# A change to a kernel

A Trainium2 kernel in Tile. Each change is traced through the code before it is run; then its result is given, and at the end why.

## The inputs

The reference program's inputs, by name, type and shape:

~~~text
x: float32 [32, 128, 2048]
cond_128: float32 [32, 128]
fside_S_0: float32 [128]
L0_cond_W0: float32 [128, 128]
L0_cond_b0: float32 [128]
L0_cond_W1: float32 [128, 128]
L0_cond_b1: float32 [128]
L0_cond_W2: float32 [128, 8]
L0_cond_b2: float32 [8]
L0_cond_weight: float32 [8, 128, 128, 1]
L0_cond_bias_k: float32 [8, 128]
L0_ffn_W: float32 [2048, 2048]
L0_ffn_bias: float32 [2048]
L0_ffn_A: float32 [16, 16, 2048]
L0_ffn_Bf: float32 [16, 2048, 16]
L0_ffn_coeffs: float32 [16]
L0_ffn_scales: float32 [16]
L1_cond_weight: float32 [128, 32, 9]
L1_cond_c_weight: float32 [128, 128]
L1_ffn_up: float32 [16, 128, 512]
L1_ffn_down: float32 [16, 512, 128]
L1_ffn_perm: int32 [2048]
~~~

## The kernel

This version passes the check below. Parts that the changes do not touch are left out, as marked.

~~~python
from contextlib import ExitStack
import concourse.bass as bass
import concourse.tile as tile
from concourse import mybir
from concourse.masks import make_identity
from concourse._compat import with_exitstack
FP = mybir.dt.float32
I32 = mybir.dt.int32
AF = mybir.ActivationFunctionType
ALU = mybir.AluOpType
AX = mybir.AxisListType
PSUM = bass.MemoryType.PSUM
DRAM = bass.MemoryType.DRAM
P = 128
B = 32
L = 2048
QW = 512
KEXP = 8
GR = 4
GC = 32
TAPS = 9
NPH = 4
NK = 4
NM = QW // NK
NQ = QW // 2
NCH = L // P
NH = 16
MC = 4
GB = 4
NG = B // GB
GT = GB * P
SLOTS = 26
SMALLS = (
    ("cond", B), ("W0", P), ("b0", 1), ("W1", P), ("b1", 1), ("W2", KEXP), ("b2", KEXP),
    ("bias_k", KEXP), ("cw", GR * P), ("fside", GR),
)
ROUNDS = ("P1", "P2", "P6", "P7", "P5", "P3", "P4")
PAIRS = {
    "P1": (0, 1, 2, 3), "P2": (0, 1, 2, 3), "P6": (0, 1, 2, 3), "P7": (0, 1, 2, 3),
    "P5": (0, 1, 2, 3), "P3": (0, 1, 2, 3), "P4": (0,),
}
MORE = {"P6": (1,), "P7": (1, 2, 3), "P3": (1, 2, 3)}
MIXES = {
    "P1": (0, 0, 0, 0, 0, 0, 2, 5),
    "P2": (0, 2, 2, 2, 2, 2, 2, 2),
    "P6": (0, 2, 1, 2, 2, 2, 2, 2),
    "P7": (0, 2, 1, 2, 1, 2, 2, 1),
    "P5": (0, 0, 0, 1, 1, 2, 2, 2),
    "P3": (0, 2, 1, 2, 1, 2, 2, 1),
    "P4": (0,) * 8,
}
ENDS = ("P1", "P4")
EARLY = 2
@with_exitstack
def adaln_ffn_kernel(
    ctx: ExitStack,
    tc: tile.TileContext,
    x: bass.AP,
    xT: bass.AP,
    smalls: bass.AP,
    mixT: bass.AP,
    WT: bass.AP,
    fbias: bass.AP,
    A: bass.AP,
    BfT: bass.AP,
    coeffs: bass.AP,
    toep: bass.AP,
    ffw: bass.AP,
    perm: bass.AP,
    out: bass.AP,
):
    nc = tc.nc
    dram = ctx.enter_context(tc.tile_pool(name="dram", bufs=1, space=DRAM))
    const = ctx.enter_context(tc.tile_pool(name="const", bufs=1))
    agp = ctx.enter_context(tc.tile_pool(name="agp", bufs=2))
    big = ctx.enter_context(tc.tile_pool(name="big", bufs=SLOTS))
    psum = ctx.enter_context(tc.tile_pool(name="psum", bufs=1, space=PSUM))
    banks = [psum.tile([P, QW], FP, name=f"bank{i}", tag=f"bank{i}") for i in range(8)]
    def slot(name, shape=(P, L)):
        return big.tile(list(shape), FP, name=name, tag="s")
    def bank():
        return banks.pop(0)
    def done(*ps):
        banks.extend(ps)
    def halves(t):
        return [t[:, r * NQ : (r + 1) * NQ] for r in range(2)]
    def scratch(name, shape=(P, L)):
        return dram.tile(list(shape), FP, name=name, tag=name)
    hx_d = [scratch(f"hx_d{g}", (L, 2, GT)) for g in range(NG)]
    wb_d = {
        (kh, oh, kc): scratch(f"wb_d{kh}{oh}{kc}")
        for kh in range(2) for oh in range(2) for kc in range(4)
    }
    t2_d = {kc: scratch(f"t2_d{kc}") for kc in range(4)}
    w1_d = scratch("w1_d", (1, L))
    red_d = scratch("red_d", (P, L // GC))
    tw_d = scratch("tw_d")
    te_d = scratch("te_d", (P, KEXP * P))
    ag_d = [scratch(f"ag_d{i}") for i in range(B // NCH)]
# ... lines 100 to 104 left out
    mix = const.tile([P, KEXP, P], FP, name="mix", tag="mix")
    att_bc = const.tile([P, B * KEXP], FP, name="att_bc", tag="att_bc")
    aggb = const.tile([P, B], FP, name="aggb", tag="aggb")
    ctxb = const.tile([P, GR, B], FP, name="ctxb", tag="ctxb")
    ctx34 = const.tile([P, GR, B], FP, name="ctx34", tag="ctx34")
    pos = const.tile([P, NH], I32, name="pos", tag="pos")
    row = const.tile([P, NH], I32, name="row", tag="row")
    orow = const.tile([P, NG, NH], I32, name="orow", tag="orow")
    wsc = const.tile([P, 2], FP, name="wsc", tag="wsc")
    cs = const.tile([P, 4], FP, name="cs", tag="cs")
    a_sb = [slot(f"a_sb{h}", (P, 4, 2, 2, P)) for h in range(2)]
    bf_sb = [slot(f"bf_sb{h}", (P, 2, 2, QW)) for h in range(2)]
    def a_load(h, k0, k1):
        nc.sync.dma_start(
            a_sb[h][:, k0:k1].rearrange("p k c t i -> p (k c t i)"),
            A[:, (4 * h + k0) * QW : (4 * h + k1) * QW],
        )
    def a_scale(h, k0, k1):
        for c in range(2):
            cols = a_sb[h][:, k0:k1, c]
            nc.vector.tensor_scalar(cols, cols, wsc[:, c : c + 1], None, ALU.mult)
    def b_load(h, q, o0=0, n=QW, eng=nc.sync):
        eng.dma_start(bf_sb[h][:, q, :, o0 : o0 + n], BfT[:, 2 * h + q, :, o0 : o0 + n])
    def warm_up():
        t = slot("warm", (P, QW))
        nc.vector.memset(t, 0.0)
        pw = bank()
        for n in (QW, QW, NQ):
            nc.tensor.matmul(pw[:, 0:n], lhsT=t[:, 0:P], rhs=t[:, 0:n], start=True, stop=True)
        done(pw)
    wsum = slot("wsum", (P, 2, 2, QW))
    def w_load(kh, oh, kc):
        t = slot(f"w_{kh}{oh}{kc}", (P, 2, 2, QW))
        nc.sync.dma_start(t.rearrange("p k o c -> p (k o c)"), WT[kh, oh, kc])
        return t
    def w_store(k, t, eng=nc.gpsimd):
        eng.dma_start(wb_d[k], t.rearrange("p k o c -> p (k o c)"))
    def w_make(k, t, between=lambda: None):
        kh, oh, kc = k
        for oi in range(2):
            for ki in range(2):
                pw = bank()
                n = QW // 2 if k == (0, 0, 0) and oi == 0 else QW
                for o0 in range(0, QW, n):
                    for c in range(2):
                        nc.tensor.matmul(
                            pw[:, o0 : o0 + n], lhsT=a_sb[kh][:, kc, c, ki],
                            rhs=bf_sb[oh][:, oi, c, o0 : o0 + n], start=(c == 0), stop=(c == 1),
                        )
                nc.vector.tensor_tensor(t[:, ki, oi], pw, t[:, ki, oi], ALU.add)
                done(pw)
                between()
        w_store(k, t)
    def a_combine(kh, tt):
        s = slot(f"sa_{kh}", (P, 4, 4, P))
        x11, x12, x21, x22 = (a_sb[kh][:, :, c, ki] for ki in range(2) for c in range(2))
        tt(s[:, 0], x21, x22, ALU.add)
        tt(s[:, 1], s[:, 0], x11, ALU.subtract)
        tt(s[:, 2], x11, x21, ALU.subtract)
        tt(s[:, 3], x12, s[:, 1], ALU.subtract)
        return {
            "P1": x11, "P2": x12, "P3": s[:, 3], "P4": x22,
            "P5": s[:, 0], "P6": s[:, 1], "P7": s[:, 2],
        }
    def b_combine(oh, tt):
        t = slot(f"tb_{oh}", (P, 4, QW))
        b11, b12, b21, b22 = (bf_sb[oh][:, oi, c] for c in range(2) for oi in range(2))
        parts = [
            (t[:, 0], b12, b11), (t[:, 1], b22, t[:, 0]), (t[:, 2], b22, b12), (t[:, 3], b21, t[:, 1])
        ]
        def part():
            if parts:
                tt(*parts.pop(0), ALU.subtract)
        return part, {
            "P1": b11, "P2": b21, "P3": b22, "P4": t[:, 3],
            "P5": t[:, 0], "P6": t[:, 1], "P7": t[:, 2],
        }
    def w_make_two(ks, ts, sa, tb):
        pxs, pys, pzs = ([bank() for _ in ks] for _ in range(3))
        def product(n, ps, first, last, ki, oi):
            for (_, _, kc), p, t in zip(ks, ps, ts):
                nc.tensor.matmul(
                    p, lhsT=sa[n][:, kc], rhs=tb[n], start=first, stop=last, skip_group_check=True
                )
                nc.vector.tensor_tensor(t[:, ki, oi], p, t[:, ki, oi], ALU.add)
        product("P1", pxs, True, False, 0, 0)
        product("P2", pzs, True, True, 0, 0)
        done(*pzs)
        product("P6", pxs, False, False, 0, 1)
        product("P5", pys, True, False, 1, 1)
        product("P7", pxs, False, False, 1, 1)
        product("P3", pys, False, True, 0, 1)
        done(*pys)
        product("P4", pxs, False, True, 1, 0)
# ... lines 199 to 201 left out
    def row_sums(oh, t):
        for ki in range(2):
            nc.vector.tensor_tensor(wsum[:, oh], wsum[:, oh], t[:, ki], ALU.add)
    def inner_weights(name, ts, between=lambda kc: None):
        t1, t2, t4 = (slot(f"{name}_t{k}", (P, 4, QW)) for k in (1, 2, 4))
        tt = nc.gpsimd.tensor_tensor
        for kc, t in enumerate(ts):
            between(kc)
            b11, b12, b21, b22 = (t[:, ki, oi] for ki in range(2) for oi in range(2))
            tt(t1[:, kc], b12, b11, ALU.subtract)
            tt(t2[:, kc], b22, t1[:, kc], ALU.subtract)
# ... lines 213 to 215 left out
        return {
            "t4": t4,
            "P1": [t[:, 0, 0] for t in ts], "P2": [t[:, 1, 0] for t in ts],
            "P3": [t[:, 1, 1] for t in ts], "P7": [t[:, 0, 1] for t in ts],
            "P4": [t4[:, kc] for kc in range(4)], "P5": [t1[:, kc] for kc in range(4)],
            "P6": [t2[:, kc] for kc in range(4)],
        }
    def x_load(g, tp, kh):
        t = slot(f"xt_{g}{tp}{kh}", (P, 2, 2, QW))
        nc.sync.dma_start(t.rearrange("p k s c -> p (k s c)"), xT[g, tp, kh])
        return t
    def part_load(n, g, shape=(P, 2, 2, QW)):
        t = slot(f"{n}_{g}", shape)
        nc.sync.dma_start(t.rearrange("p k s c -> p (k s c)"), part_d[n, g])
        return t
    def part_store(n, g, t, eng=nc.gpsimd):
        eng.dma_start(part_d[n, g], t.rearrange("p k s c -> p (k s c)"))
    def pieces(out, a, b, op):
        for i in range(2):
            for j in range(2):
                nc.gpsimd.tensor_tensor(out[:, i, j], a[:, i, j], b[:, i, j], op)
    def outer_sums(g, ts):
        b, a, c = ts
        pieces(b, b, a, ALU.add)
        if g < EARLY:
            part_store("s1", g, b)
        pieces(a, b, c, ALU.subtract)
        part_store("s2", g, a)
        return a
    def x_loads(r, g):
        if g < EARLY and r in ("P6", "P5"):
            return [part_load("s2" if r == "P6" else "s1", g)]
        return {
            "P1": lambda: [x_load(g, 0, 0)],
            "P2": lambda: [x_load(g, 0, 1)],
            "P6": lambda: [x_load(g, 1, 0), x_load(g, 1, 1), x_load(g, 0, 0)],
            "P7": lambda: [x_load(g, 0, 0), x_load(g, 1, 0)],
            "P5": lambda: [x_load(g, 1, 0), x_load(g, 1, 1)],
            "P4": lambda: [x_load(g, 1, 1)],
            "P3": lambda: [x_load(g, 0, 1), part_load("s2", g)],
        }[r]()
    def x_combine(r, g, ts):
        a = ts[0]
        tt = nc.gpsimd.tensor_tensor
        if r == "P6" and len(ts) > 1:
            a = outer_sums(g, ts)
        if r in ("P7", "P5", "P3") and len(ts) > 1:
            pieces(a, a, ts[1], ALU.add if r == "P5" else ALU.subtract)
        xa[steps.index((r, g))] = a
        s = ss[steps.index((r, g))] = slot(f"s_{r}{g}", (P, 4, QW))
# ... lines 266 to 270 left out
        return {
            "P1": a11, "P2": a12, "P3": s[:, 3], "P4": a22,
            "P5": s[:, 0], "P6": s[:, 1], "P7": s[:, 2],
        }
    xa, ss = {}, {}
    ADDED = {
        "P1": [(None, "p1")],
        "P2": [("p1", "c00")],
        "P6": [("p1", "u1")],
        "P7": [("u1", "u2")],
        "P5": [("u1", "u3"), ("u2", "c11")],
        "P4": [("u2", "c10")],
        "P3": [("u3", "c01")],
    }
    def multiply(r, g, lhs, rhs, olds, between):
        px, py, pz = bank(), bank(), bank()
        accs = olds if olds[0] is not None else [slot(f"m_{r}{g}", (P, 2, 2, QW))]
        fresh = set()
        def add(si, oi, ps):
            for acc in accs:
                to = acc[:, si, oi]
                if olds[0] is not None or (si, oi) in fresh:
                    nc.vector.tensor_tensor(to, ps, to, ALU.add)
                else:
                    nc.scalar.copy(to, ps)
            fresh.add((si, oi))
        def product(k, ps, first, last):
            for kc in range(4):
                nc.tensor.matmul(
                    ps, lhsT=lhs[k][:, bass.ts(kc, P)], rhs=rhs[k][kc],
                    start=first and kc == 0, stop=last and kc == 3, skip_group_check=True,
                )
# ... lines 303 to 314 left out
        between(3)
        product("P7", px, False, False)
        add(1, 1, px)
        between(4)
        product("P3", py, False, True)
        add(0, 1, py)
        done(py)
# ... lines 322 to 324 left out
        done(px)
        for (_, new), acc in zip(ADDED[r], accs):
            part_store(new, g, acc, nc.sync)
    def third_weights(name, rhs):
        others, quarters = [], []
        for i, k in enumerate(("P2", "P4")):
            t = slot(f"{name}_q{i}", (P, 4, 2, NQ))
            q = {"P1": [], "P2": [], "P3": [], "P4": [], "P5": [], "P6": [], "P7": []}
            for kc in range(2):
                (r11, r12), (r21, r22) = (halves(rhs[k][2 * h + kc]) for h in range(2))
# ... lines 335 to 353 left out
    def in_pair(r, g):
        return g // 2 in PAIRS[r]
    rest = []
    def third_inputs(i, eng, later=False):
# ... lines 358 to 362 left out
        rest.append((t[:, 0], x21, x22, ALU.add))
        rest.append((t[:, 1], t[:, 0], x11, ALU.subtract))
        if not later:
            sums_rest(eng, 2)
        rest.append((t[:, 2], x11, x21, ALU.subtract))
        rest.append((t[:, 3], x12, t[:, 1], ALU.subtract))
        if eng is nc.gpsimd:
            sums_rest(eng)
        return {
            "P1": x11, "P2": x12, "P3": t[:, 3], "P4": x22,
            "P5": t[:, 0], "P6": t[:, 1], "P7": t[:, 2],
        }
    def sums_rest(eng, n=4):
        for _ in range(min(n, len(rest))):
            eng.tensor_tensor(*rest.pop(0))
    def more_weights(name, rhs):
        quarters, ops = [], []
        for i, k in enumerate(("P3", "P7")):
            t = slot(f"{name}_v{i}", (P, 4, 2, NQ))
            q = {"P1": [], "P2": [], "P3": [], "P4": [], "P5": [], "P6": [], "P7": []}
            for kc in range(2):
                (r11, r12), (r21, r22) = (halves(rhs[k][2 * h + kc]) for h in range(2))
                for n, r in zip(q, (r11, r21, r22, t[:, 3, kc], t[:, 0, kc], t[:, 1, kc], t[:, 2, kc])):
                    q[n].append(r)
                ops += [
                    (t[:, 0, kc], r12, r11), (t[:, 1, kc], r22, t[:, 0, kc]),
                    (t[:, 2, kc], r22, r12), (t[:, 3, kc], r21, t[:, 1, kc]),
                ]
            quarters.append(q)
        for op in ops[:8]:
            nc.gpsimd.tensor_tensor(*op, ALU.subtract)
        return quarters, ops[8:]
    def more_inputs(i):
        (x11, x12), (x21, x22) = (
            [ss[n][:, 2:4, h * NQ : (h + 1) * NQ] for h in range(2)] for n in (i, i + 1)
        )
        tt = nc.gpsimd.tensor_tensor
        t = slot(f"sv_{i}", (P, 4, 2, NQ))
        tt(t[:, 0], x21, x22, ALU.add)
        tt(t[:, 1], t[:, 0], x11, ALU.subtract)
        tt(t[:, 2], x11, x21, ALU.subtract)
        tt(t[:, 3], x12, t[:, 1], ALU.subtract)
        return {
            "P1": x11, "P2": x12, "P3": t[:, 3], "P4": x22,
            "P5": t[:, 0], "P6": t[:, 1], "P7": t[:, 2],
        }
    def in_more(r, g):
        return g // 2 in MORE.get(r, ())
    def multiply_more(r, g, lhs, rhs, accs, between, families):
        px, py = bank(), bank()
        if g % 2 == 0:
            both = [accs]
            held.extend((both, {}, {}))
        both, *sums = held
        if g % 2:
            both.append(accs)
        def add(ps, *to):
            for si, oi in to:
                for acc in accs:
                    nc.vector.tensor_tensor(acc[:, si, oi], ps, acc[:, si, oi], ALU.add)
        def product(k, ps, first, last):
            for kc in range(4):
                nc.tensor.matmul(
                    ps, lhsT=lhs[k][:, bass.ts(kc, P)], rhs=rhs[k][kc],
                    start=first and kc == 0, stop=last and kc == 3, skip_group_check=True,
                )
        def quarter(n, k):
            quarters, x = families[n]
            qs = sums[n]
            if k in ("P1", "P5", "P2"):
                qs[k] = bank()
            ps = qs[{"P6": "P1", "P7": "P1", "P4": "P1", "P3": "P5"}.get(k, k)]
            first, last = k in ("P1", "P2", "P5"), k in ("P2", "P3", "P4")
            for i, out in enumerate(halves(ps)):
                for kc in range(2):
                    nc.tensor.matmul(
                        out, lhsT=x[k][:, 1 - i if n else i, bass.ts(kc, P)],
                        rhs=quarters[i][k][kc],
                        start=first and i == 0 and kc == 0, stop=last and i == 1 and kc == 1,
                        skip_group_check=True,
                    )
            b, h = {
                "P1": (0, 0), "P2": (0, 0), "P6": (0, 1), "P5": (1, 1), "P7": (1, 1),
                "P3": (0, 1), "P4": (1, 0),
            }[k]
            cols = slice(h * NQ, (h + 1) * NQ)
            for acc in both[b]:
                part = acc[:, :, n, cols]
                nc.vector.tensor_tensor(
                    part, ps.rearrange("p (s n) -> p s n", s=2), part, ALU.add
                )
                if n:
                    part = acc[:, 1, 0, cols]
                    nc.vector.tensor_tensor(part, ps[:, NQ : 2 * NQ], part, ALU.add)
            if last:
                done(ps)
        def quarters_of(*nks):
            if g % 2:
                for n, k in nks:
                    quarter(n, k)
        product("P1", px, True, False)
        add(px, (0, 0))
        between(0)
        quarters_of((0, "P6"), (0, "P5"))
        if g % 2:
            sums_rest(nc.vector)
        product("P5", py, True, True)
        add(py, (1, 1), (0, 1))
        done(py)
        between(1)
        quarters_of((1, "P6"), (0, "P7"))
        product("P6", px, False, True)
        add(px, (0, 1), (1, 1), (1, 0))
        done(px)
        between(2)
        if g % 2 == 0:
            quarter(0, "P1")
            quarter(0, "P2")
            between(3)
            quarter(1, "P1")
            between(4)
            quarter(1, "P2")
            between(5)
            return
        quarters_of((1, "P5"), (0, "P3"))
        between(3)
        quarters_of((1, "P7"), (0, "P4"))
        between(4)
        quarters_of((1, "P3"))
        between(5)
        quarters_of((1, "P4"))
        held.clear()
        for b, accs in enumerate(both):
            for (_, new), acc in zip(ADDED[r], accs):
                part_store(new, g - 1 + b, acc, nc.sync)
    def multiply_third(r, g, lhs, rhs, olds, between, quarters, sq):
        px, py = bank(), bank()
        accs = olds if olds[0] is not None else [slot(f"m_{r}{g}", (P, 2, 2, QW))]
        fresh = set()
        if sq:
            both = [held.pop(), accs]
        def add(si, oi, ps):
            for acc in accs:
                to = acc[:, si, oi]
                if olds[0] is not None or (si, oi) in fresh:
                    nc.vector.tensor_tensor(to, ps, to, ALU.add)
                else:
                    nc.scalar.copy(to, ps)
            fresh.add((si, oi))
        def product(k, ps, first, last):
            for kc in range(4):
                nc.tensor.matmul(
                    ps, lhsT=lhs[k][:, bass.ts(kc, P)], rhs=rhs[k][kc],
                    start=first and kc == 0, stop=last and kc == 3, skip_group_check=True,
                )
        def quarter(k, to):
            if k in ("P1", "P5", "P2"):
                qs[k] = bank()
            ps = qs[{"P6": "P1", "P7": "P1", "P4": "P1", "P3": "P5"}.get(k, k)]
            first, last = k in ("P1", "P2", "P5"), k in ("P2", "P3", "P4")
            for i, out in enumerate(halves(ps)):
                for kc in range(2):
                    nc.tensor.matmul(
                        out, lhsT=sq[k][:, i, bass.ts(kc, P)], rhs=quarters[i][k][kc],
                        start=first and i == 0 and kc == 0, stop=last and i == 1 and kc == 1,
                        skip_group_check=True,
                    )
            b, h = to
            for acc in both[b]:
                part = acc[:, :, 0, h * NQ : (h + 1) * NQ]
                nc.vector.tensor_tensor(
                    part, ps.rearrange("p (s n) -> p s n", s=2), part, ALU.add
                )
            if last:
                done(ps)
        qs = {}
        turns = [
            (("P1", (0, 0)), ("P2", (0, 0))), (("P6", (0, 1)), ("P5", (1, 1))),
            (("P7", (1, 1)), ("P3", (0, 1))), (("P4", (1, 0)),),
        ]
        def turn(n, now):
            if sq and now:
                for k, to in turns[n]:
                    quarter(k, to)
        early = r not in ENDS
        product("P1", px, True, False)
        add(0, 0, px)
        between(0)
        turn(0, early)
        if sq:
            sums_rest(nc.vector)
        product("P5", py, True, False)
        add(1, 1, py)
        between(1)
        turn(1, early)
        product("P6", px, False, False)
        add(0, 1, px)
        between(2)
        turn(2, early)
        product("P3", py, False, True)
        add(0, 1, py)
        done(py)
        between(3)
        turn(3, early)
        product("P7", px, False, True)
        add(1, 1, px)
        add(1, 0, px)
        done(px)
        turn(0, not early)
        between(4)
        turn(1, not early)
        turn(2, not early)
        between(5)
        turn(3, not early)
        if not sq:
            held.append(accs)
            return
        for b, accs in enumerate(both):
            for (_, new), acc in zip(ADDED[r], accs):
                part_store(new, g - 1 + b, acc, nc.scalar if (r, g) == ("P1", 5) else nc.sync)
    held = []
    def outer_weights(r, kc):
        def get(d):
            t = slot(f"wo_{r}{kc}", (P, 2, 2, QW))
            nc.sync.dma_start(t.rearrange("p k o c -> p (k o c)"), d)
            return t
        def w(kh, oh):
            return wb_d[kh, oh, kc]
        srcs = {
            "P6": [w(1, 1), w(0, 1), w(0, 0)],
            "P7": [w(1, 1), w(0, 1)],
            "P5": [w(0, 1), w(0, 0)],
            "P4": [w(1, 0), t2_d[kc]],
            "P3": [w(1, 1)],
        }[r]
        ts = [get(d) for d in srcs]
        def combine():
            if len(ts) > 1:
                pieces(ts[0], ts[0], ts[1], ALU.subtract)
            if len(ts) > 2:
                pieces(ts[0], ts[0], ts[2], ALU.add)
                nc.gpsimd.dma_start(t2_d[kc], ts[0].rearrange("p k o c -> p (k o c)"))
            return ts[0]
        return combine
    ags = {}
    late, ins, pms, xgs, x1ts, va, vb, hts, open_ = {}, {}, {}, {}, {}, {}, {}, {}, {}
    def mixed_kernel(b, ks):
        if ks[0] == 0:
            ags[b] = agp.tile([P, P], FP, name=f"ags_{b}", tag="ag")
        ag = ags[b]
        for k in ks:
            att = att_bc[:, b * KEXP + k : b * KEXP + k + 1]
            if k == 0:
                nc.vector.tensor_scalar(ag, mix[:, 0], att, None, ALU.mult)
            else:
                nc.vector.scalar_tensor_tensor(ag, mix[:, k], att, ag, ALU.mult, ALU.add)
        if ks[-1] == KEXP - 1:
            nc.scalar.dma_start(ag_d[b // NCH][:, bass.ts(b % NCH, P)], ags.pop(b))
    def mix_loads(b):
        g, tp, s = b // GB, b % GB // 2, b % 2
        ag = agp.tile([P, P], FP, name=f"agl_{b}", tag="ag")
        nc.sync.dma_start(ag, ag_d[b // NCH][:, bass.ts(b % NCH, P)])
        u = slot(f"u_{b}", (P, NPH, QW))
        for oh in range(2):
            nc.sync.dma_start(
                u[:, 2 * oh : 2 * oh + 2].rearrange("p o c -> p (o c)"),
                part_d[f"c{tp}{oh}", g][:, s * 1024 : (s + 1) * 1024],
            )
        xt = slot(f"x_{b}", (P, NPH, QW))
        nc.sync.dma_start(xt.rearrange("p f n -> p (f n)"), x[b])
        ins[b] = u, xt, ag
    def mix_bias(b):
        xt = ins[b][1]
        for f in range(NPH):
            nc.gpsimd.tensor_tensor(xt[:, f], xt[:, f], late["fb"][:, f], ALU.add)
    def mix_begin(b):
        pms[b] = [bank() for f in range(NPH)]
        for f, pm in enumerate(pms[b]):
            nc.scalar.mul(pm, late["w1"][:, f], aggb[:, b : b + 1])
    def mix_work(b):
        u, xt, ag = ins.pop(b)
        c, j = divmod(b, 2)
        if j == 0:
            xgs[c] = [slot(f"xg_{c}_{i}", (P, 2, 2, QW)) for i in range(2)]
        for f, pm in enumerate(pms.pop(b)):
            nc.tensor.matmul(
                pm, lhsT=ag, rhs=u[:, f], start=False, stop=True, skip_group_check=True
# ... lines 650 to 656 left out
    def store(c, o, h, t):
        g, j = c // 2, c % 2
        nc.sync.dma_start(
            hx_d[g][:, o, j * 2 * P : (j + 1) * 2 * P].rearrange(
                "(p h s) t -> p h s t", h=2, s=2 * NM // GC
            )[:, h],
            t.rearrange("p k s j r c -> p (k s) (j r c)"),
        )
    def rows_tile(name):
        return slot(name, (P, 2, NM // GC, 2, GR, GC))
    def rows(t, k, i, v):
        for r in range(2):
            nc.vector.transpose(
                t[:, k, :, :, 2 * i + r].rearrange("p s j c -> p j s c"),
                v[:, r].rearrange("p j (s c) -> p j s c", c=GC),
            )
    def residual_rows(c, j, h):
# ... lines 674 to 683 left out
        if j == 1:
            store(c, 1, h, x1ts.pop((c, h)))
    def conv_inputs(c, i, part):
        xg = xgs[c][i].rearrange("p r j n -> p (r j) n")
# ... lines 688 to 692 left out
        if part < 2:
# ... lines 694 to 703 left out
            if part == 0:
# ... lines 705 to 707 left out
                stt(v[2], o1, 2.0, e1, ALU.mult, ALU.add)
            else:
                tt(v[1], e0, o0, ALU.subtract)
                stt(v[3], o1, -2.0, e1, ALU.mult, ALU.add)
        else:
            v0, v5 = (vb[c][:, i, q].rearrange("p (r m) -> p r m", r=4) for q in range(2))
            stt(v0, d[1], -5.0, d[3], ALU.mult, ALU.add)
# ... lines 715 to 718 left out
    def conv_product(ps, k, i, v, first, last):
        for r, (out, rhs) in enumerate(zip(halves(ps), halves(v))):
            w = late["tw"][:, k - 1] if 1 <= k <= 4 else late["te"][:, k // 5]
            nc.tensor.matmul(
                out, lhsT=w[:, 2 * i + r], rhs=rhs,
                start=first and r == 0, stop=last and r == 1, skip_group_check=True,
            )
    def biased(out, ps, c, i, bias, scale):
        for r in range(2):
            for j in range(2):
                part = slice((2 * r + j) * NM, (2 * r + j + 1) * NM)
                b = 2 * c + j
                nc.scalar.activation(
                    out[:, part], ps[:, part], AF.Identity,
                    bias=bias[:, 2 * i + r, b : b + 1], scale=scale,
                )
    def conv_tile(n):
        return late["cv"][:, n]
    def conv_begin(c, i):
        px, py = bank(), bank()
        v = va[c, i]
        conv_product(px, 1, i, v[:, 0], True, False)
        conv_product(py, 3, i, v[:, 2], True, False)
        q, s = conv_tile(0), conv_tile(1)
        biased(q, px, c, i, ctxb, 2.0)
        nc.scalar.mul(s, py, 2.0)
        open_[c, i] = px, py, q, s
    def conv_middle(c, i):
        px, py, q, s = open_[c, i]
        v = va[c, i]
        conv_product(px, 2, i, v[:, 1], False, False)
        conv_product(py, 4, i, v[:, 3], False, True)
        r = conv_tile(2)
        biased(r, py, c, i, ctxb, 2.0)
        nc.vector.tensor_tensor(q, q, px, ALU.subtract)
        nc.vector.tensor_tensor(s, s, py, ALU.subtract)
        nc.vector.tensor_tensor(v[:, 2], px, r, ALU.add)
        done(py)
        open_[c, i] = px, q, s, r
    def conv_end(c, i):
        px, q, s, r = open_.pop((c, i))
        y = va[c, i]
        pd = bank()
# ... lines 762 to 770 left out
    def conv_rows(c, i):
        if i == 0:
            hts[c] = [rows_tile(f"ht_{c}{h}") for h in range(2)]
        y = va.pop((c, i))
        for k in (1, 2, 3, 0):
            rows(hts[c][k // 2], k % 2, i, y[:, k].rearrange("p (r j m) -> p r j m", r=2, j=2))
        if i == 1:
            for h, t in enumerate(hts.pop(c)):
                store(c, 0, h, t)
    def stage(k, f):
        for c in range(B // 2):
            n = k - (8 * c - 21)
            if -2 <= n <= 9:
                f(c, n)
    def stage_first(c, n):
        if n in (-2, 1):
            mix_loads(2 * c + (n == 1))
        if n in (-1, 2):
            mix_bias(2 * c + (n == 2))
    def stage_second(c, n):
        if n in (6, 9):
            conv_middle(c, int(n == 9))
        if n in (5, 8):
            conv_inputs(c, int(n == 8), 1)
        if n in (0, 2):
            mix_begin(2 * c + n // 2)
    def stage_third(k):
        stage(k, third_products)
        stage(k, third_rest)
    def third_products(c, n):
        if n in (5, 8):
            conv_begin(c, int(n == 8))
        if n in (6, 9):
            conv_end(c, int(n == 9))
        if n in (0, 2):
            mix_work(2 * c + n // 2)
    def third_rest(c, n):
        if n in (6, 9):
            conv_rows(c, int(n == 9))
        if n == 3:
            residual_rows(c, 0, 0)
            residual_rows(c, 0, 1)
        if n in (4, 5, 7, 8):
            conv_inputs(c, int(n > 5), 2 * (n in (5, 8)))
        if n in (4, 5):
            residual_rows(c, 1, n - 4)
        if n == 8:
            xgs.pop(c)
    ws = []
    t_ring, gl_ring = [], []
    def rings():
        for i in range(3):
            t = slot(f"t_{i}", (P, 2, 2, GT))
            t_ring.extend(t[:, j] for j in range(2))
        for i in range(2):
            t = slot(f"gl_{i}", (P, MC, GT))
            gl_ring.extend(t[:, m] for m in range(MC))
    def gather(g, h, t):
        nc.gpsimd.indirect_dma_start(
            out=t.rearrange("p k t -> p (k t)"), out_offset=None,
            in_=hx_d[g].rearrange("l k t -> l (k t)"),
            in_offset=bass.IndirectOffsetOnAxis(ap=row[:, h : h + 1], axis=0),
        )
    def gather_two(k):
        for i in range(2):
            ts[k + i] = t_ring.pop(0)
            gather(*heads[k + i], ts[k + i])
    def ffn_up(g, h, t):
        gl = [gl_ring.pop(0) for m in range(MC)]
        w = ws[h // 2][:, h % 2]
        for m in range(MC):
            pu = bank()
            nc.tensor.matmul(
                pu, lhsT=w[:, m * P : (m + 1) * P], rhs=t[:, 0], start=True, stop=True
            )
            nc.scalar.activation(gl[m], pu, AF.Gelu)
            done(pu)
        return gl
    def ffn_down(g, h, gl, t):
        pd = bank()
        w = ws[h // 2][:, h % 2]
        for m in range(MC):
# ... lines 853 to 855 left out
            )
        gl_ring.extend(gl)
        nc.vector.tensor_tensor(t[:, 1], pd, t[:, 1], ALU.add)
        done(pd)
        nc.gpsimd.indirect_dma_start(
            out=out, out_offset=bass.IndirectOffsetOnAxis(ap=orow[:, g, h : h + 1], axis=0),
            in_=t[:, 1], in_offset=None,
        )
        t_ring.append(t)
    def pair(k):
        t = slot(f"ws{k}", (P, 2, 8 * P))
        nc.sync.dma_start(t.rearrange("p h w -> p (h w)"), ffw[k])
        ws.append(t)
    def late_loads():
        late["cv"] = slot("cv", (P, NPH, QW))
        late["tw"] = slot("tw_l", (P, 4, GR, P))
        nc.sync.dma_start(late["tw"].rearrange("p k r c -> p (k r c)"), tw_d)
        late["w1"] = slot("w1", (P, NPH, QW))
        nc.sync.dma_start(late["w1"].rearrange("p f n -> p (f n)"), w1_d.to_broadcast([P, L]))
        late["fb"] = slot("fb", (P, NPH, QW))
        nc.sync.dma_start(
            late["fb"].rearrange("p f n -> p (f n)"), fbias.to_broadcast([P, L])
        )
    def small():
        sm = slot("small")
        used = [0]
        def take(rows, cols):
            used[0] += cols
            return sm[0:rows, used[0] - cols : used[0]]
# ... lines 885 to 911 left out
        nc.vector.tensor_reduce(mx, lg, AX.X, ALU.max)
        nc.vector.tensor_scalar(lg, lg, mx, None, ALU.subtract)
        nc.scalar.activation(ex, lg, AF.Exp)
        nc.vector.tensor_reduce(su, ex, AX.X, ALU.add)
        nc.vector.reciprocal(rs, su)
        nc.vector.tensor_scalar(att, ex, rs, None, ALU.mult)
        nc.vector.tensor_tensor(
            adiag.rearrange("b (c k) -> b c k", k=KEXP),
# ... lines 920 to 933 left out
        col, line = take(GC, 4 * 16), take(GC, 4 * 16)
# ... lines 935 to 976 left out
        nc.vector.tensor_scalar(
            orow[:, 0], pos, 0x1FC, None, ALU.bitwise_and
        )
        yield
        nc.vector.tensor_scalar(orow[:, 1], pos, 9, None, ALU.logical_shift_right)
        nc.vector.tensor_tensor(row, row, orow[:, 0], ALU.add)
        yield
        nc.vector.tensor_tensor(row, row, orow[:, 1], ALU.add)
        for g in range(NG):
            nc.vector.tensor_scalar(orow[:, g], pos, g * L, None, ALU.add)
            if g % 2 == 1:
                yield
        ab = att_bc.rearrange("p (b k) -> p b k", k=KEXP)
        nc.vector.tensor_scalar(aggb, ab[:, :, 0], bk[:, 0:1], None, ALU.mult)
        for k in range(1, KEXP):
            nc.vector.scalar_tensor_tensor(
# ... lines 993 to 996 left out
        for r in range(GR):
# ... lines 998 to 1000 left out
            )
            nc.vector.tensor_scalar(ctxb[:, r], p4[:, :B], fb[:, r : r + 1], None, ALU.add)
            done(p4)
            if r % 2 == 1:
                yield
        nc.vector.tensor_scalar(ctx34, ctxb, 0.75, None, ALU.mult)
        yield
    ctx.enter_context(tc.manual_schedule())
    made = []
    blocks = [
        (kh, oh, kc) for kh, oh in ((0, 0), (0, 1), (1, 1), (1, 0)) for kc in range(4)
    ]
    steps = [(r, g) for r in ROUNDS for g in range(NG)]
    warm_up()
    nc.scalar.dma_start(cs, coeffs)
    nc.vector.tensor_tensor(wsc, cs[:, 0:2], cs[:, 2:4], ALU.mult)
    a_load(0, 0, 1)
    a_scale(0, 0, 1)
    b_load(0, 0, 0, QW // 2, nc.scalar)
    b_load(0, 0, QW // 2, QW // 2)
    b_load(0, 1)
    a_load(0, 1, 4)
    a_scale(0, 1, 4)
    wt = {k: w_load(*k) for k in blocks[0:2]}
    for q in range(2):
        b_load(1, q)
    wt[blocks[2]] = w_load(*blocks[2])
    xs = {0: [x_load(0, 0, 0)]}
    wt[blocks[3]] = w_load(*blocks[3])
    for k in blocks[4:6]:
        wt[k] = w_load(*k)
    nc.gpsimd.memset(wsum, 0.0)
    lhs, sa, tb = {}, {}, {}
    sa[0] = a_combine(0, nc.gpsimd.tensor_tensor)
    first = [wt.pop(k) for k in blocks[0:4]]
    part, tb[1] = b_combine(1, nc.vector.tensor_tensor)
    def make_first(kc):
        t = first[kc]
        if kc == 3:
            w_make(blocks[kc], t, part)
        else:
            w_make(blocks[kc], t)
        made.append(blocks[kc])
        if kc == 2:
            lhs[0] = x_combine(*steps[0], xs.pop(0))
        nc.gpsimd.tensor_tensor(wsum[:, 0, 1], wsum[:, 0, 1], t[:, 0, 1], ALU.add)
    rhs = inner_weights("P1", first, make_first)
    a_load(1, 0, 4)
    unsummed, unsummed_first = [], list(first)
    olds = {}
    chain = small()
    nxt, waiting, ts, quarter_ops, more_ops = {}, {}, {}, [], []
    mixes = [(b, k) for b in range(B) for k in range(KEXP)]
    heads = [(g, h) for g in range(NG) for h in range(NH)]
    def olds_load(i):
        r, g = steps[i]
        olds[i] = [old and part_load(old, g) for old, _ in ADDED[r]]
    for i, (r, g) in enumerate(steps):
        ri = i // NG
        last_round = ri + 1 == len(ROUNDS)
        if i + 1 < len(steps):
            if i + 1 not in xs:
                xs[i + 1] = x_loads(*steps[i + 1])
            if not last_round:
                lhs[i + 1] = x_combine(*steps[i + 1], xs.pop(i + 1))
                if g == 2 * PAIRS[r][0]:
                    quarters, quarter_ops = third_weights(r, rhs)
                if in_pair(r, g) and g % 2 == 0 and g > 0:
                    if r != "P6":
                        sq = third_inputs(i, nc.gpsimd)
                    elif in_more(r, g):
                        sq = third_inputs(i, nc.vector, True)
                if in_more(r, g) and g % 2 == 0:
                    sv = more_inputs(i)
                if r in MORE and g == 2 * MORE[r][0] - 1:
                    more, more_ops = more_weights(r, rhs)
        if i == 0:
            olds_load(0)
        if i + 1 < len(steps) and not last_round and i != NG - 1:
            olds_load(i + 1)
        ahead = i + 2 < len(steps) and ri > 0 and not last_round
        if ahead and steps[i + 2][0] != "P6":
            xs[i + 2] = x_loads(*steps[i + 2])
        if g == NG - (1 if ri else 2) and ri < len(ROUNDS) - 1:
            nxt = inner_weights(ROUNDS[ri + 1], [nxt[kc] for kc in range(4)])
        if ri == 0:
            ks = blocks[4 + 2 * g : 6 + 2 * g]
            if ks:
                two = [wt.pop(k) for k in ks]
                w_make_two(ks, two, sa[ks[0][0]], tb[ks[0][1]])
                made.extend(ks)
                if g == 1:
                    a_scale(1, 0, 4)
                    sa[1] = a_combine(1, nc.gpsimd.tensor_tensor)
                if g == 3:
                    part, tb[0] = b_combine(0, nc.gpsimd.tensor_tensor)
                    for _ in range(4):
                        part()
                for k, t in zip(ks, two):
                    unsummed.append((k[1], t))
                    if k[:2] == (1, 0):
                        nxt[k[2]] = t
        elif ri + 1 < len(ROUNDS):
            for k, combine in waiting.items():
                nxt[k] = combine()
            waiting = {}
            if 2 <= g < 6:
                waiting[g - 2] = outer_weights(ROUNDS[ri + 1], g - 2)
        if last_round and g == 0:
            quarters, quarter_ops = third_weights(r, rhs)
            late_loads()
        if last_round and g == 2:
            late["te"] = mix.rearrange("p (k r) c -> p k r c", k=2)
            nc.sync.dma_start(mix.rearrange("p k c -> p (k c)"), te_d)
        k0 = 3 * (g - NG)
        if last_round:
            stage(k0, stage_first)
        k_early = g if r == "P2" else -1
        if 0 <= k_early < EARLY:
            early_x = [x_load(k_early, *k) for k in ((1, 0), (1, 1), (0, 0))]
        def between(j):
            if j == 3 and 0 <= k_early < EARLY:
                outer_sums(k_early, early_x)
            b = (ri - 1) * (NG - 2) + g + 1 if ri > 0 else g - (NG - 2)
            if j < 4:
                for _ in range(MIXES[r][g]):
                    if mixes:
                        b, k = mixes.pop(0)
                        mixed_kernel(b, (k,))
            if ri == 0 and j == 2:
                for k in blocks[6 + 2 * g : 8 + 2 * g]:
                    wt[k] = w_load(*k)
            if i and j < 4 and quarter_ops:
                nc.vector.tensor_tensor(*quarter_ops.pop(0), ALU.subtract)
            if j < 4 and more_ops:
                nc.vector.tensor_tensor(*more_ops.pop(0), ALU.subtract)
            if i == NG - 1 and j == 3:
                olds_load(i + 1)
            if j == 3 and ahead and steps[i + 2][0] == "P6":
                xs[i + 2] = x_loads(*steps[i + 2])
            if ri == 0 and unsummed and (j in (1, 3) and (i, j) != (1, 3) or (i, j) == (3, 2)):
                row_sums(*unsummed.pop())
            if (i, j) in ((2, 5), (3, 0), (3, 4), (4, 0)) and unsummed_first:
                t = unsummed_first.pop(0)
                tt = nc.vector.tensor_tensor
                tt(wsum[:, 0, 0], wsum[:, 0, 0], t[:, 0, 0], ALU.add)
                tt(wsum[:, 0], wsum[:, 0], t[:, 1], ALU.add)
            if last_round:
                if j == 1 and i + 1 < len(steps):
                    lhs[i + 1] = x_combine(*steps[i + 1], xs.pop(i + 1))
                    olds_load(i + 1)
                if j == 4 and i + 2 < len(steps):
                    xs[i + 2] = x_loads(*steps[i + 2])
                if j in (2, 4):
                    stage(k0 + j // 2, stage_first)
                if j % 2:
                    stage_third(k0 + j // 2)
                else:
                    stage(k0 + j // 2, stage_second)
        if in_more(r, g):
            multiply_more(
                r, g, lhs.pop(i), rhs, olds.pop(i), between, ((quarters, sq), (more, sv))
            )
        elif in_pair(r, g):
            multiply_third(
                r, g, lhs.pop(i), rhs, olds.pop(i), between, quarters, sq if g % 2 else None
            )
        else:
            multiply(r, g, lhs.pop(i), rhs, olds.pop(i), between)
        xa.pop(i - 1, None)
        ss.pop(i - 1, None)
        if in_more(r, g) and r == "P6":
            sums_rest(nc.vector, 2)
        elif in_pair(r, g) and g % 2 == 0 and (g == 0 or r == "P6" or last_round):
            sq = third_inputs(i, nc.gpsimd if r in ENDS else nc.vector)
        next(chain, None)
        if i > 4:
            next(chain, None)
        if last_round and g >= 6:
            pair(g - 6)
        if last_round and g == 7:
            rings()
            gather_two(0)
        if g == NG - 1 and ri + 1 < len(ROUNDS):
            rhs = nxt
            nxt = {}
    assert not mixes
    before = None
    for k, (g, h) in enumerate(heads):
        if k % 2 == 0 and k + 2 < len(heads):
            gather_two(k + 2)
        stage(k, stage_first)
        if k % 2 == 0 and k // 2 + 2 < NH // 2:
            pair(k // 2 + 2)
        t = ts.pop(k)
        gl = ffn_up(g, h, t)
        stage(k, stage_second)
        if before is not None:
            ffn_down(*before)
        stage_third(k)
        before = (g, h, gl, t)
    ffn_down(*before)
def kernel(**inputs):
# ... lines 1204 to 1217 left out
    A = a["L0_ffn_A"].reshape(2, P, 2, 2, 4, P)
    BfT = a["L0_ffn_Bf"].transpose(0, 2, 1).reshape(2, P, L)
    WT = a["L0_ffn_W"].T[:, order].reshape(2, 2, 4, P, 2, 2, QW)
# ... lines 1221 to 1224 left out
    smalls = {
# ... lines 1226 to 1231 left out
        "b2": np.tile(a["L0_cond_b2"], (P, 1)),
        "bias_k": a["L0_cond_bias_k"].T[chan],
        "cw": np.tile(cw1, (1, 1, NPH, 1)),
        "fside": np.tile(a["fside_S_0"].reshape(GR, GC).T, (NPH, 1)),
# ... lines 1236 to 1254 left out
    for name, v in laid.items():
        v = np.ascontiguousarray(v)
        arrays[f"in_{name}"] = v
        args.append(
            nc.dram_tensor(f"in_{name}", v.shape, mybir.dt.from_np(v.dtype), kind="ExternalInput").ap()
        )
    args.append(nc.dram_tensor("out_0", (NG * L, GT), FP, kind="ExternalOutput").ap())
# ... lines 1262 to 1267 left out
~~~

## The check

Each version is built for the chip and then run in the instruction-level simulator with its race detector on. The run must end, and the outputs must be finite and agree with the reference within bounds. A version can fail by a data race, a semaphore race, a deadlock, NaN or inf, wrong values, a read of memory that it has not written, or a refusal by the build. The simulator fills memory that was never written with NaN and refuses most reads of bytes that still belong to an earlier tile. Tile gives a tile its slot at its first write; tiles of one tag take their slots in the order in which the code first writes them, while other ready work may be reordered; a deadlock over slots is found when the kernel is built.

## Change 1, to the kernel above

~~~diff
--- before.py
+++ after.py
@@ -410,6 +410,11 @@
         return g // 2 in MORE.get(r, ())
     def multiply_more(r, g, lhs, rhs, accs, between, families):
         px, py = bank(), bank()
+        fresh = accs[0] is None
+        early = not fresh
+        if fresh:
+            accs = [slot(f"m_{r}{g}", (P, 2, 2, QW))]
+        untouched = [(si, oi) for si in range(2) for oi in range(2)] if fresh else []
         if g % 2 == 0:
             both = [accs]
             held.extend((both, {}, {}))
@@ -419,7 +424,11 @@
         def add(ps, *to):
             for si, oi in to:
                 for acc in accs:
-                    nc.vector.tensor_tensor(acc[:, si, oi], ps, acc[:, si, oi], ALU.add)
+                    if (si, oi) in untouched:
+                        untouched.remove((si, oi))
+                        nc.scalar.copy(acc[:, si, oi], ps)
+                    else:
+                        nc.vector.tensor_tensor(acc[:, si, oi], ps, acc[:, si, oi], ALU.add)
         def product(k, ps, first, last):
             for kc in range(4):
                 nc.tensor.matmul(
@@ -456,21 +465,21 @@
                     nc.vector.tensor_tensor(part, ps[:, NQ : 2 * NQ], part, ALU.add)
             if last:
                 done(ps)
-        def quarters_of(*nks):
-            if g % 2:
+        def quarters_of(*nks, now=True):
+            if g % 2 and now:
                 for n, k in nks:
                     quarter(n, k)
         product("P1", px, True, False)
         add(px, (0, 0))
         between(0)
-        quarters_of((0, "P6"), (0, "P5"))
+        quarters_of((0, "P6"), (0, "P5"), now=early)
         if g % 2:
             sums_rest(nc.vector)
         product("P5", py, True, True)
         add(py, (1, 1), (0, 1))
         done(py)
         between(1)
-        quarters_of((1, "P6"), (0, "P7"))
+        quarters_of((1, "P6"), (0, "P7"), now=early)
         product("P6", px, False, True)
         add(px, (0, 1), (1, 1), (1, 0))
         done(px)
@@ -484,6 +493,8 @@
             quarter(1, "P2")
             between(5)
             return
+        quarters_of((0, "P6"), (0, "P5"), (0, "P7"), now=fresh)
+        quarters_of((1, "P6"), now=fresh)
         quarters_of((1, "P5"), (0, "P3"))
         between(3)
         quarters_of((1, "P7"), (0, "P4"))
@@ -492,6 +503,9 @@
         between(5)
         quarters_of((1, "P4"))
         held.clear()
+        if fresh:
+            folds.extend((g - 1 + b, accs[0]) for b, accs in enumerate(both))
+            return
         for b, accs in enumerate(both):
             for (_, new), acc in zip(ADDED[r], accs):
                 part_store(new, g - 1 + b, acc, nc.sync)
@@ -544,7 +558,7 @@
             if sq and now:
                 for k, to in turns[n]:
                     quarter(k, to)
-        early = r not in ENDS
+        early = r not in ENDS and r != "P5"
         product("P1", px, True, False)
         add(0, 0, px)
         between(0)
@@ -577,10 +591,13 @@
         if not sq:
             held.append(accs)
             return
+        if r == "P5":
+            folds.extend((g - 1 + b, accs[0]) for b, accs in enumerate(both))
+            return
         for b, accs in enumerate(both):
             for (_, new), acc in zip(ADDED[r], accs):
                 part_store(new, g - 1 + b, acc, nc.scalar if (r, g) == ("P1", 5) else nc.sync)
-    held = []
+    held, folds = [], []
     def outer_weights(r, kc):
         def get(d):
             t = slot(f"wo_{r}{kc}", (P, 2, 2, QW))
@@ -1054,7 +1071,7 @@
     heads = [(g, h) for g in range(NG) for h in range(NH)]
     def olds_load(i):
         r, g = steps[i]
-        olds[i] = [old and part_load(old, g) for old, _ in ADDED[r]]
+        olds[i] = [None] if r == "P5" else [old and part_load(old, g) for old, _ in ADDED[r]]
     for i, (r, g) in enumerate(steps):
         ri = i // NG
         last_round = ri + 1 == len(ROUNDS)
@@ -1078,6 +1095,9 @@
             olds_load(0)
         if i + 1 < len(steps) and not last_round and i != NG - 1:
             olds_load(i + 1)
+        fold = folds.pop(0) if folds else None
+        if fold:
+            fold += ([part_load(old, fold[0]) for old, _ in ADDED["P5"]],)
         ahead = i + 2 < len(steps) and ri > 0 and not last_round
         if ahead and steps[i + 2][0] != "P6":
             xs[i + 2] = x_loads(*steps[i + 2])
@@ -1134,6 +1154,12 @@
                 nc.vector.tensor_tensor(*quarter_ops.pop(0), ALU.subtract)
             if j < 4 and more_ops:
                 nc.vector.tensor_tensor(*more_ops.pop(0), ALU.subtract)
+            if fold and j > 1:
+                n, si = divmod(j - 2, 2)
+                t = fold[2][n]
+                nc.vector.tensor_tensor(t[:, si], t[:, si], fold[1][:, si], ALU.add)
+                if si:
+                    part_store(ADDED["P5"][n][1], fold[0], t, nc.scalar)
             if i == NG - 1 and j == 3:
                 olds_load(i + 1)
             if j == 3 and ahead and steps[i + 2][0] == "P6":
~~~

### Trace

1. Hunks in order.
- `multiply_more` head: adds `fresh`, `early`, `untouched` and perhaps a slot `m_{r}{g}`, tag "s".
- Its `add`: `nc.scalar.copy` for untouched parts.
- `quarters_of(..., now=)`: gates quarter products and their PSUM banks.
- Two more `quarters_of` calls with `now=fresh`.
- Tail: `folds.extend` and return when fresh.
- `multiply_third`: `early` is now false for P5.
- Its tail: P5 pushes two entries to `folds` and skips `part_store`.
- `held, folds = [], []`.
- `olds_load`: P5 gets `[None]`.
- Step loop: pops one fold, loads u1 and u2 into two "s" slots.
- `between`: for j 2 to 5, VectorE adds, then stores on the scalar queue.

2. Is the fresh path of `multiply_more` ever taken? `MORE` has P6, P7 and P3. Their `ADDED` entries name p1, u1 and u3, so `accs[0]` is a tile, `fresh` is False and `early` True. The first calls run as before and the extra calls do nothing. This part is inert.

3. P5 is in `PAIRS` for all four pairs, so it goes to `multiply_third` with `olds == [None]`. Then `accs = [slot("m_P5g")]`. Is every part written before it is accumulated? P1 copies (0,0), P5 copies (1,1), P6 copies (0,1), P3 adds (0,1), and P7 adds (1,1) and copies (1,0). The quarters come after, since `turn(0, not early)` follows `add(1, 0, px)`. The even step's accumulator, popped from `held`, is complete by then. Nothing unwritten is read.

4. Fold arithmetic. `fold` is `(g, acc, [u1, u2])`. j=2,3 give n=0, si=0,1, then a store to u3. j=4,5 give n=1, then a store to c11. Both multiply functions used in P5 and P3 call `between` for 0 to 5. `t[:, si]` and `fold[1][:, si]` are both [128, 2, 512] fp32 in SBUF, legal on VectorE. The sums equal the old u1 + products and u2 + products.

5. Do the readers of u3 come too early? Step g=1 pushes folds 0 and 1, which run at g=2 and g=3. Step g=7 pushes 6 and 7, which run at P3 g=0 and g=1. u3 of group 0 is loaded at P5 g=7, after its store at g=2. u3 of group 6 is loaded at P3 g=5. c11 is read only in the last stage. The sources u1 and u2 are stored in P6 and P7. The DRAM order stands.

6. PSUM: px and py are two banks. With late turns, both are returned before `turn(0, not early)`. The quarters hold at most P1 and P5, with P2 opened and closed at once. This is P1's order and fits eight banks.

7. Now the slots. All "s" tiles share 26 slots, and first writes follow code order. Formerly P5's accumulators were loads issued one step ahead. Now the accumulator's first write is the ScalarE copy of product P1 inside the step. Which tiles come before it in the code, and can all of them get slots?

8. Take P5 g=7 (i=39). The order of new tiles is: `s_P30` from `x_combine`; u3 of group 0 from `olds_load(40)`; the two fold loads for group 5; two tiles of `x_loads` for P3 g=1 (`ahead` is true); then t1, t2, t4 of `inner_weights("P3", ...)`, since `g == NG - 1` with ri=4; and only then `m_P57`.

9. Tiles alive at the point where `m_P57` needs its slot:
- rhs of P5: four weight tiles plus t1, t2, t4, 7 in all. The full products use P1, P5, P6, P3 and P7, and the quarters use P2 and P4.
- The four P3 weight tiles from `outer_weights`: 4.
- The new t1, t2, t4: 3.
- quarters q0, q1: 2.
- xa and s of g=7, and xa and s of P3 g=0: 4.
- sq of the pair: 1.
- prefetch for P3 g=1: 2.
- u3 of group 0: 1.
- `m_P56`, in `held`: 1.
- fold 5: `m_P55`, u1 and u2: 3.
- `m_P57`: 1.

The sum is 29. xa of g=6 probably stays too, but the lines of `third_inputs` that would show it are left out, so it is not counted.

10. Which of these can be released before the first copy into `m_P57`? TensorE can run P1 into px and P5 into py, and P5 is the last use of rhs t1, so one slot comes back: 28. Product P6 writes px, which `nc.scalar.copy(to, ps)` must read first. That copy waits for the slot. So P6, P3, P7 and all quarters of step 7 wait, and the weight tiles, q0, q1, xa, s and sq stay.

11. Could the folds release their three? The j=2 add is in front of the blocked VectorE work and can run. The j=3 add follows `add(0, 1, py)` after P3 in VectorE's queue. The Trainium skill's PSUM page makes that queue strict FIFO. P3 is behind P6 on TensorE, whose matmuls start in program order by the same page. So u1 is not stored, u2 is not touched, and `m_P55` stays.

12. Could the other tiles leave? The prefetch and u3 tiles wait for steps of P3. The four P3 weights and the new t1, t2, t4 are P3's rhs. `m_P56` waits for the quarters of step 7. None leaves.

13. Is the overflow alone a fault? Not necessarily: before the change, the same step also wrote more tiles than slots. There the four accumulators were loaded before `inner_weights`, so step 7's products needed no new slot, and could release slots to GpSimd. Now `m_P57` is behind t1, t2, t4 in the slot order. Without them and without itself, 25 tiles are held by the count of step 9, and 24 after rhs t1 leaves. Two of the three new tiles fit, the third waits, and so does `m_P57`. With xa of g=6 it is tighter by one. GpSimd waits for a slot that TensorE would release, TensorE waits for ScalarE's copy, and ScalarE waits for the slot behind GpSimd's.

14. Cross-check with P1, which also uses fresh accumulators. It calls `inner_weights` at g=6. At its g=7 there are no prefetches (`ri > 0` fails), no folds and no u3, so the same count gives 23, or 24 with xa of g=6. That fits 26, so the way of counting agrees with a round that passes.

15. Forecast: values, DRAM order and PSUM look sound. The slot cycle at the last step of round P5 does not depend on timing, because slot order and engine order are fixed there. The build should find a deadlock over the slots of tag "s". Left-out lines could change the count by a tile, which leaves a small doubt.

Verdict before the run: it deadlocks (chance of passing: 8 in 100).

### Result

The version deadlocked.

~~~text
DeadlockException: Deadlock detected!
Tile P3_t2_3771 (needed by I-3774, InstTensorTensor from kernel.py::212) is waiting for a slot of tag 's' of pool 'big' (bufs=26); all of that tag's slots are held by P3_t1_3770, P5_q0_3253, P5_q1_3258, P5_t2_3150, P5_t4_3151, m_P55_3608, m_P56_3708, s2_1_3768, s_P30_3755, s_P57_3690, sq_38_3695, u1_5_3762, u2_5_3764, u3_0_3760, wo_P30_3400, wo_P31_3452, wo_P32_3549, wo_P33_3606, wo_P50_2718, wo_P51_2790, wo_P52_2908, wo_P53_2976, xt_001_3704, xt_101_3766, xt_610_3545, xt_710_3602.
If the tiles on a line above must be live at the same time, raise bufs= for their tag or give some of them another tag.
  line 1288, in kernel: with tile.TileContext(nc) as tc:
~~~

## Trying a fix

Step 13 found this cycle. `P3_t2_3771` waits with all 26 slots held, `P3_t1_3770` among them; without that tile 25 are held, leaving one for `m_P57`. Round P5's `inner_weights` call must therefore follow `multiply_third`; rounds without fresh accumulators at that step can keep its place.

~~~diff
--- before.py
+++ after.py
@@ -1102,5 +1102,5 @@
         if ahead and steps[i + 2][0] != "P6":
             xs[i + 2] = x_loads(*steps[i + 2])
-        if g == NG - (1 if ri else 2) and ri < len(ROUNDS) - 1:
+        if g == NG - (1 if ri else 2) and ri < len(ROUNDS) - 1 and r != "P5":
             nxt = inner_weights(ROUNDS[ri + 1], [nxt[kc] for kc in range(4)])
         if ri == 0:
@@ -1209,4 +1209,6 @@
             gather_two(0)
         if g == NG - 1 and ri + 1 < len(ROUNDS):
+            if r == "P5":
+                nxt = inner_weights(ROUNDS[ri + 1], [nxt[kc] for kc in range(4)])
             rhs = nxt
             nxt = {}
~~~

`m_P57` now comes before `P3_t1`, `P3_t2` and `P3_t4` in slot order and takes the 26th slot, freed by P5's t1. Step 7 can then finish and release far more than three slots. The fit is exact, so one uncounted tile would break it. Steps 0 and 1 of P3 count about 21 and 25 tiles with their folds; left-out lines or a hidden second fault remain the risk. Chance of passing: 83 in 100.

The patched version passed the check.

The run confirms the cause: with `inner_weights` behind step 7 in round P5, the slots suffice, and no second fault shows in the simulator (the patched version was not run on a chip). Neither hunk works alone, so they were tested together. The patch cures the fault and keeps the folds. The try's "must therefore follow `multiply_third`" is too strict: the call need only stand behind the first copy into `m_P57`, and `between(0)` of that step is already behind it. That place was not run.

## Why change 1 failed

The deciding rule, stated by the check, is that tiles of one tag are first written in code order. A tile whose first write stands inside a step therefore queues behind every tile of its tag that the code first writes before it. Before the change, the accumulators of step 7 were loaded one step ahead, in front of `inner_weights`, so its products needed no new slot and could free slots for the sums.

On a chip. The build stops while the instructions are being ordered, so no program exists and nothing reaches a chip.

The trace in hindsight. The forecast was right, and by the real cause. Steps 8 to 13 decided it, with step 13 closing the cycle.

Step 13 follows the count of step 9, which left xa of g=6 out, so its "25 tiles are held by the count of step 9, and 24 after rhs t1 leaves" is one low against the run: the numbers are 26 and 25. So "Two of the three new tiles fit" should be one. The step itself allowed for this, and the message settles it, since `xt_610` is among the holders.

Step 14 says "the same count gives 23", but does not test whether `wsum` or the tile of `small` is still held; left-out lines decide that, so its cross-check is weak.

The pass of the patched version bears out steps 3 to 6: values, DRAM order and PSUM were sound. The trace named no second fault, and none showed.

To carry over. When a change moves the first write of a tile later in the code, as with an accumulator that was loaded a step ahead, list the same-tag tiles now first written before it, and check that they and it all get slots without a release that waits for that tile.
